# A change to a kernel

A Trainium2 kernel in Tile for eight cores. Each change is traced through the code before it is run; then its result is given, and at the end why.

## The inputs

From the reference program:

~~~python
kernel_name = 'mk_adj_resnorm_d1_adj_r2_e8f7cf'
~~~

The reference program's inputs, by name, type and shape, before any split over the cores:

~~~text
x: bfloat16 [32, 256, 384]
adj: bfloat16 [32, 256, 256]
L0_gnn_wq: bfloat16 [384, 384]
L0_gnn_bq: bfloat16 [384]
L0_gnn_wk: bfloat16 [384, 384]
L0_gnn_bk: bfloat16 [384]
L0_gnn_wv: bfloat16 [384, 384]
L0_gnn_bv: bfloat16 [384]
L0_gnn_wo: bfloat16 [384, 384]
L0_gnn_bo: bfloat16 [384]
L0_gnn_w1: bfloat16 [384, 1536]
L0_gnn_b1: bfloat16 [1536]
L0_gnn_w2: bfloat16 [1536, 384]
L0_gnn_b2: bfloat16 [384]
L0_gnn_alpha1: bfloat16 [384]
L0_gnn_gamma1: bfloat16 [384]
L0_gnn_alpha2: bfloat16 [384]
L0_gnn_gamma2: bfloat16 [384]
~~~

## The kernel

This version passes the check below.

~~~python
import concourse.bass as bass
from concourse import mybir
from concourse.libnrt import PhysicalAddress, get_fabric, logical_to_physical_core_id
BF = mybir.dt.bfloat16
F32 = mybir.dt.float32
ACT = mybir.ActivationFunctionType
ALU = mybir.AluOpType
NB, T, D, H, DH, F = 4, 256, 384, 8, 48, 1536
TOK = NB * T
SCALE = DH ** -0.5
def input_shard_spec():
    c = ("core_a", "core_b", "hbm")
    return {"x": (c, None, None), "adj": (c, None, None)}
def kernel(tc, ins, outs):
    nc = tc.nc
    out = outs[0]
    g = {k[7:]: v for k, v in ins.items() if k.startswith("L0_gnn_")}
    x, adj = ins["x"], ins["adj"]
    xf = x[:, :, :].rearrange("b t d -> (b t) d")
    with (
        tc.sbuf_pool(name="const", bufs=1) as cp,
        tc.sbuf_pool(name="work", bufs=2) as wp,
        tc.psum_pool(name="psA", bufs=2) as psA,
        tc.psum_pool(name="psB", bufs=2) as psB,
        tc.psum_pool(name="psT", bufs=2) as psT,
    ):
        xt = cp.tile([128, 8, D], BF, name="xt")
        wqk = wp.tile([128, 2, 3, D], BF, name="wqk", tag="pT")
        wq, wk = wqk[:, 0], wqk[:, 1]
        wv = cp.tile([128, 3, D], BF, name="wv")
        wo = cp.tile([128, 3, D], BF, name="wo")
        w1 = cp.tile([128, 3, F], BF, name="w1")
        w2 = cp.tile([128, 12, D], BF, name="w2")
        ad = wp.tile([128, NB, 2, T], BF, name="ad", tag="pT")
        R = cp.tile([8, 128], BF, name="R")
        R2 = cp.tile([18, 128], BF, name="R2")
        warm = cp.tile([128, 512], BF, name="warm")
        eps = cp.tile([128, 2], F32, name="eps")
        ident = cp.tile([128, 128], BF, name="ident")
        ones = cp.tile([128, 128], BF, name="ones")
        wqp = cp.tile([128, 3, H, 64], BF, name="wqp")
        wkp = cp.tile([128, 3, H, 64], BF, name="wkp")
        va = cp.tile([128, 8, H, 50], BF, name="va")
        mhalf = cp.tile([128, 2], F32, name="mhalf")
        kw = {k: g[k][:, :].rearrange("(c p) f -> p c f", p=128) for k in ("wq", "wk", "wv", "wo", "w1", "w2")}
        xk = xf.rearrange("(n p) d -> p n d", p=128)
        nc.vector.memset(warm[:], 0.0)
        nc.vector.memset(R[:], 0.0)
        nc.gpsimd.memset(ones[:], 1.0)
        nc.sync.dma_start(out=xt[:, 0:4], in_=xk[:, 0:4])
        nc.scalar.dma_start(out=wq, in_=kw["wq"])
        nc.sync.dma_start(out=wk, in_=kw["wk"])
        nc.gpsimd.affine_select(out=ident[:], in_=ones[:], compare_op=ALU.is_equal, fill=0.0,
                                base=0, pattern=[[-1, 128]], channel_multiplier=1)
        for i, v_ in enumerate(("bq", "bk")):
            nc.scalar.dma_start(out=R[4 * i:4 * i + 4, :].rearrange("q (j e) -> q j e", j=2)[:, :, 0:DH],
                                in_=g[v_][:].rearrange("(q j d) -> q j d", q=4, j=2))
        for (v_, a, n) in (("bv", 8, 3), ("gamma1", 11, 3), ("b1", 14, 12)):
            nc.gpsimd.dma_start(out=R2[a - 8:a - 8 + n, :], in_=g[v_][:].rearrange("(n p) -> n p", p=128))
        nc.sync.dma_start(out=wv[:], in_=kw["wv"])
        nc.sync.dma_start(out=ad[:, 0:2], in_=adj[0:2, :, :].rearrange("b (n p) k -> p b n k", p=128))
        nc.sync.dma_start(out=xt[:, 4:8], in_=xk[:, 4:8])
        nc.sync.dma_start(out=ad[:, 2:4], in_=adj[2:4, :, :].rearrange("b (n p) k -> p b n k", p=128))
        nc.sync.dma_start(out=wo[:], in_=kw["wo"])
        rows = {}
        def load_row(v_):
            t_ = cp.tile([128, D], BF, name="r_" + v_)
            nc.sync.dma_start(out=t_[:], in_=g[v_][:].unsqueeze(0).broadcast_to([128, D]))
            rows[v_] = t_
        for v_ in ("bo", "alpha1", "gamma1", "b2"):
            load_row(v_)
        nc.sync.dma_start(out=w1[:], in_=kw["w1"])
        for v_ in ("alpha2", "gamma2"):
            load_row(v_)
        nc.sync.dma_start(out=w2[:], in_=kw["w2"])
        nc.vector.memset(wqp[:, :, :, DH:64], 0.0)
        nc.vector.memset(wkp[:, :, :, DH:64], 0.0)
        nc.vector.memset(va[:, :, :, DH:DH + 1], 1.0)
        nc.vector.memset(mhalf[:], -0.5)
        nc.vector.memset(eps[:, 0:1], 1e-6)
        nc.vector.memset(eps[:, 1:2], 1e-5)
        nc.vector.tensor_copy(wqp[:, :, :, 0:DH], wq.rearrange("p c (h e) -> p c h e", h=H))
        nc.vector.tensor_copy(wkp[:, :, :, 0:DH], wk.rearrange("p c (h e) -> p c h e", h=H))
        cols = cp.tile([128, 8], F32, name="cols")
        cols2 = cp.tile([128, 18], F32, name="cols2")
        bqs = cp.tile([128, 4], F32, name="bqs")
        bvb = cp.tile([128, 3, 128], BF, name="bvb")
        def warm_up(k):
            pw = psA.tile([128, 2, 512], F32, name="s")
            for i in range(k):
                nc.tensor.matmul(pw[:, i % 2, :], warm[:, 0:128], warm[:], start=True, stop=True)
        def columns1():
            ptr = psT.tile([128, 8], BF, name="tp")
            nc.tensor.transpose(ptr[:], R[:], ident[0:8, 0:8])
            nc.vector.tensor_copy(cols[:], ptr[:])
            nc.vector.tensor_scalar(bqs[:], cols[:, 0:4], SCALE, None, ALU.mult)
        def columns2():
            ptr = psT.tile([128, 18], BF, name="tp")
            nc.tensor.transpose(ptr[:], R2[:], ident[0:18, 0:18])
            nc.vector.tensor_copy(cols2[:], ptr[:])
            nc.vector.tensor_copy(bvb[:], ptr[:, 0:3].unsqueeze(2).broadcast_to([128, 3, 128]))
        qT = [cp.tile([128, 4, 512], BF, name=f"qT{i}") for i in range(2)]
        kT = [cp.tile([128, 4, 512], BF, name=f"kT{i}") for i in range(2)]
        ea = [cp.tile([128, 2, T], BF, name=f"ea{b}") for b in range(NB)]
        sums = cp.tile([128, 8, H], F32, name="sums")
        xT = [cp.tile([128, 3, 512], BF, name=f"xT{i}") for i in range(2)]
        x1T = [cp.tile([128, 3, 512], BF, name=f"x1T{i}") for i in range(2)]
        x1b = [cp.tile([128, D], BF, name=f"x1b{i}") for i in range(8)]
        xb = [cp.tile([128, D], BF, name=f"xb{i}") for i in range(8)]
        xg = [cp.tile([128, D], BF, name=f"xg{i}") for i in range(8)]
        every = cp.tile([128, 56, D], BF, name="every")
        mine = cp.tile([128, 8, D], BF, name="mine")
        rbo = cp.tile([128, D], BF, name="rbo")
        g1b = cp.tile([128, D], BF, name="g1b")
        def rstd(ssq, n, scale, eps):
            v_ = wp.tile([128, n], F32, name="rv")
            nc.gpsimd.tensor_scalar(v_[:], ssq, scale, eps, ALU.mult, ALU.add)
            r_ = wp.tile([128, n], F32, name="rr")
            nc.gpsimd.tensor_tensor(r_[:], v_[:], mhalf[:, 0:n], ALU.pow)
            return r_
        def rstd_act(ssq, scale, which):
            v_ = wp.tile([128, 1], F32, name="rv")
            nc.scalar.activation(v_[:], ssq, ACT.Sqrt, bias=eps[:, which:which + 1], scale=scale)
            r_ = wp.tile([128, 1], F32, name="rr")
            nc.vector.reciprocal(r_[:], v_[:])
            return r_
        def x_transpose(n):
            pt = psT.tile([128, 3, 128], BF, name="tp")
            for c in range(3):
                nc.tensor.transpose(pt[:, c, :], xt[:, n, c * 128:(c + 1) * 128], ident[:])
            dst = xT[n // 4][:, :, (n % 4) * 128:(n % 4 + 1) * 128]
            if n % 2:
                nc.scalar.copy(dst, pt[:])
            else:
                nc.vector.tensor_copy(dst, pt[:])
        def adj_transpose(b):
            pa = psT.tile([128, 2, 2, 128], BF, name="tp")
            for kt in range(2):
                for qt in range(2):
                    nc.tensor.transpose(pa[:, kt, qt, :], ad[:, b, qt, kt * 128:(kt + 1) * 128], ident[:])
            nc.scalar.activation(ea[b][:], pa[:].rearrange("p k n t -> p k (n t)"), ACT.Exp)
        def qk(hf, pr, evacuate=True):
            ps = psA.tile([128, 2, 512], F32, name="s")
            for i, w_ in enumerate((wqp, wkp)):
                for c in range(3):
                    nc.tensor.matmul(ps[:, i, :], w_[:, c, 2 * pr:2 * pr + 2, :].rearrange("p h e -> p (h e)"),
                                     xT[hf][:, c, :], start=(c == 0), stop=(c == 2))
            if evacuate:
                qk_evacuate(hf, pr, ps)
            return ps
        def qk_evacuate(hf, pr, ps):
            nc.scalar.activation(qT[hf][:, pr], ps[:, 0, :], ACT.Identity, bias=bqs[:, pr:pr + 1], scale=SCALE)
            nc.vector.tensor_scalar(kT[hf][:, pr], ps[:, 1, :], cols[:, 4 + pr:5 + pr], None, ALU.add)
        def vproj(n):
            ps = psB.tile([128, D], F32, name="mm")
            for c in range(3):
                nc.tensor.matmul(ps[:], xT[n // 4][:, c, (n % 4) * 128:(n % 4 + 1) * 128], wv[:, c, :],
                                 start=(c == 0), stop=(c == 2))
            nc.vector.tensor_copy(va[:, n, :, 0:DH], ps[:].rearrange("p (h e) -> p h e", h=H))
        pTs = {}
        def scores(b, pr):
            o = b % 2 * T
            if pr == 0:
                pTs[b] = wp.tile([128, H, 2, T], BF, name="pT", tag="pT")
            ps = psA.tile([128, 2, 512], F32, name="s")
            for kt in range(2):
                for j in range(2):
                    nc.tensor.matmul(ps[:, j, kt * 256:(kt + 1) * 256],
                                     kT[b // 2][64 * j:64 * j + 64, pr, o + kt * 128:o + kt * 128 + 128],
                                     qT[b // 2][64 * j:64 * j + 64, pr, o:o + T], start=True, stop=True)
            e_ = wp.tile([128, 2, 512], BF, name="e_")
            nc.scalar.activation(e_[:], ps[:], ACT.Exp)
            nc.vector.tensor_tensor(pTs[b][:, 2 * pr:2 * pr + 2].rearrange("p j k t -> p j (k t)"), e_[:],
                                    ea[b][:].rearrange("p k t -> p (k t)").unsqueeze(1).broadcast_to([128, 2, 512]),
                                    ALU.mult)
        ctxs, xns = {}, {}
        def pv(n):
            b, qt = n // 2, n % 2
            pc = psB.tile([128, H, 49], F32, name="mm")
            for h in range(H):
                for kt in range(2):
                    nc.tensor.matmul(pc[:, h, :], pTs[b][:, h, kt, qt * 128:(qt + 1) * 128],
                                     va[:, 2 * b + kt, h, 0:49], start=(kt == 0), stop=(kt == 1))
            nc.vector.tensor_copy(sums[:, n, :], pc[:, :, 48])
            rs = wp.tile([128, H], F32, name="rs")
            nc.vector.reciprocal(rs[:], sums[:, n, :])
            ctxs[n] = wp.tile([128, H, DH], BF, name="ctx")
            nc.vector.tensor_tensor(ctxs[n][:], pc[:, :, 0:DH], rs[:].unsqueeze(2).broadcast_to([128, H, DH]), ALU.mult)
        def ctx_transpose(n):
            pt = psT.tile([128, 3, 128], BF, name="tp")
            c2 = ctxs[n][:].rearrange("p h e -> p (h e)")
            for c in range(3):
                nc.tensor.transpose(pt[:, c, :], c2[:, c * 128:(c + 1) * 128], ident[:])
            ctxs[n] = wp.tile([128, 3, 128], BF, name="ctxT")
            nc.scalar.copy(ctxs[n][:], pt[:])
        def wo_norm(n):
            po = psB.tile([128, D], F32, name="mm")
            for c in range(3):
                nc.tensor.matmul(po[:], ctxs[n][:, c, :], wo[:, c, :], start=(c == 0), stop=(c == 2))
            y = wp.tile([128, D], BF, name="y")
            nc.vector.tensor_tensor(y[:], po[:], xb[n][:], ALU.add)
            sq = wp.tile([128, D], BF, name="sq")
            ssq = wp.tile([128, 1], F32, name="ssq")
            nc.scalar.activation(sq[:], y[:], ACT.Square, accum_out=ssq[:])
            r_ = rstd(ssq[:], 1, 1.0 / D, 1e-6)
            xns[n] = wp.tile([128, D], BF, name="xn")
            nc.vector.scalar_tensor_tensor(xns[n][:], y[:], r_[:], rows["alpha1"][:], ALU.mult, ALU.mult)
            nc.gpsimd.tensor_tensor(x1b[n][:], xns[n][:], g1b[:], ALU.add)
        def x1_transpose(n):
            pt = psT.tile([128, 3, 128], BF, name="tp")
            for c in range(3):
                nc.tensor.transpose(pt[:, c, :], xns[n][:, c * 128:(c + 1) * 128], ident[:])
            nc.vector.tensor_tensor(x1T[n // 4][:, :, (n % 4) * 128:(n % 4 + 1) * 128], pt[:],
                                    cols2[:, 3:6].unsqueeze(2).broadcast_to([128, 3, 128]), ALU.add)
        hTs = {}
        def ff1(gr, part):
            w = 256 if gr else 512
            k = 1024 // w
            if part == 0:
                hTs[gr] = wp.tile([128, 12, w], BF, name="hT", tag="hT")
            src = x1T[1][:, :, (gr - 1) * 256:gr * 256] if gr else x1T[0][:]
            ps = psA.tile([128, k, w], F32, name="s")
            for j in range(k):
                m = k * part + j
                for c in range(3):
                    nc.tensor.matmul(ps[:, j, :], w1[:, c, m * 128:(m + 1) * 128], src[:, c],
                                     start=(c == 0), stop=(c == 2))
                nc.scalar.activation(hTs[gr][:, m, :], ps[:, j, :], ACT.Silu, bias=cols2[:, 6 + m:7 + m])
        def residual_g(n):
            nc.gpsimd.tensor_tensor(xg[n][:], xt[:, n], rows["gamma2"][:], ALU.add)
        def ff2(n):
            residual_g(n)
            gr, i = (n // 2 - 1, n % 2) if n > 3 else (0, n)
            pz = psB.tile([128, D], F32, name="mm")
            for m in range(12):
                nc.tensor.matmul(pz[:], hTs[gr][:, m, i * 128:(i + 1) * 128], w2[:, m, :], start=(m == 0), stop=(m == 11))
            y2 = wp.tile([128, D], BF, name="y2")
            nc.vector.tensor_tensor(y2[:], pz[:], x1b[n][:], ALU.add)
            sq = wp.tile([128, D], BF, name="sq")
            ssq = wp.tile([128, 1], F32, name="ssq")
            nc.scalar.activation(sq[:], y2[:], ACT.Square, accum_out=ssq[:])
            r_ = rstd_act(ssq[:], 1.0 / D, 0) if n > 5 else rstd(ssq[:], 1, 1.0 / D, 1e-6)
            v1 = wp.tile([128, D], BF, name="v1")
            nc.vector.tensor_tensor(v1[:], y2[:], rows["alpha2"][:], ALU.mult)
            v = wp.tile([128, D], BF, name="v")
            nc.vector.scalar_tensor_tensor(v[:], v1[:], r_[:], xg[n][:], ALU.mult, ALU.add)
            st = wp.tile([128, 6], F32, name="st")
            nc.vector.bn_stats(st[:], v[:])
            mv = wp.tile([128, 2], F32, name="mv")
            nc.vector.bn_aggr(mv[:], st[:])
            r2 = rstd_act(mv[:, 1:2], 1.0, 1) if n > 5 else rstd(mv[:, 1:2], 1, 1.0, 1e-5)
            nc.vector.tensor_scalar(mine[:, n, :], v[:], mv[:, 0:1], r2[:], ALU.subtract, ALU.mult)
        def row_const():
            pr_ = psB.tile([128, D], F32, name="mm")
            for c in range(3):
                nc.tensor.matmul(pr_[:], bvb[:, c, :], wo[:, c, :], start=(c == 0), stop=(c == 2))
            nc.vector.tensor_tensor(rbo[:], pr_[:], rows["bo"][:], ALU.add)
            nc.gpsimd.tensor_tensor(g1b[:], rows["gamma1"][:], rows["b2"][:], ALU.add)
        def residual_b(n):
            nc.gpsimd.tensor_tensor(xb[n][:], xt[:, n], rbo[:], ALU.add)
        steps = """
        WU12 XT0 XT1 XT2 XT3 QC AT0 QK01 S00 QK02 S01 AT1 QK03 S02 VP0 S03 VP1 S10 VP2 S11 VP3 S12 AT2 AT3 S13
        RC RB0 RB1 XT4 XT5 PV0 XT6 PV1 XT7 QK10 CT0 CT1 RB2 RB3 QK11 WO0 WO1 PV2 QK12 PV3 XN0 QK13 XN1 CT2 CT3 VP4 WO2
        VP5 WO3 VP6 VP7 XN2 XN3 FA00 FA01 FA02 FA03 FA04 FA05 RB4 RB5
        S20 S21 FB0 S22 S23 S30 FB1 PV4 S31 PV5 S32 CT4 FB2 CT5 S33 WO4 PV6 WO5 PV7 FB3 CT6 CT7 RB6 RB7 XN4 XN5 WO6 WO7
        FA10 FA11 XN6 FA12 XN7 FB4 FB5 FA20 FA21 FA22 FB6 FB7
        """.split()
        def qk_first():
            ps = qk(0, 0, False)
            columns1()
            columns2()
            qk_evacuate(0, 0, ps)
        call = dict(QC=qk_first, WU=warm_up, XT=x_transpose, AT=adj_transpose, QK=qk, S=scores, VP=vproj, PV=pv, CT=ctx_transpose, WO=wo_norm,
                    XN=x1_transpose, FA=ff1, FB=ff2, RC=row_const, RB=residual_b, RG=residual_g)
        def run(names):
            for st_ in names:
                k = st_.rstrip("0123456789")
                arg = st_[len(k):]
                call[k](*([int(arg)] if k == "WU" else (int(c) for c in arg)))
        ov = out[:, :, :].rearrange("(r b) (t p) d -> r p (b t) d", b=NB, p=128)
        fabric = get_fabric()
        pieces = ((0, 2), (2, 4), (4, 5), (5, 6), (6, 7), (7, 8))
        def exchange(cc, which):
            for arm in tc.SwitchCoreId([mybir.EngineType.Pool, mybir.EngineType.SP]):
                rank = arm.logical % 8
                first = arm.logical - rank
                def address(r):
                    return PhysicalAddress.from_phys(logical_to_physical_core_id(first + r, arm.node_id_4),
                                                     node_id=arm.node_id_4)
                def mask(r):
                    me, to = address(r), address(0)
                    return fabric.reachable_engines(me.rid, int(me.se_id), to.rid, int(to.se_id))
                for gi in which:
                    lo, hi = pieces[gi]
                    w = hi - lo
                    if rank:
                        to = address(0)
                        cc.remote_dma(every[:, lo * 7 + (rank - 1) * w: lo * 7 + rank * w, :], mine[:, lo:hi, :],
                                      remote_sem=cc.sems[gi], pid=to.pnc, routing_id=to.rid, dma_engine_mask=mask(rank))
                    else:
                        nc.sync.dma_start(out=ov[0, :, lo:hi], in_=mine[:, lo:hi, :])
                        if gi == 0:
                            cc.wait_entry_barrier(synchronizes=[every[:]])
                        cc.wait_inc(cc.sems[gi], sum(bin(mask(r)).count("1") for r in range(1, 8)), acquire=[every[:]])
                        got = every[:, lo * 7:hi * 7].rearrange("p (r t) d -> p r t d", t=w)
                        for t in range(w):
                            nc.sync.dma_start(out=ov[1:8, :, lo + t].rearrange("r p d -> p r d"), in_=got[:, :, t])
        cut1 = steps.index("XN4")
        with tc.collective(replica_groups=[list(range(8))], shared_outs=[every[:]], sems=len(pieces)) as cc:
            run(steps[:cut1])
            exchange(cc, [0, 1])
            run(steps[cut1:])
            exchange(cc, [2, 3, 4, 5])
~~~

## The check

Each version is built for the chip and then run in the instruction-level simulator with its race detector on. The run must end, and the outputs must be finite and agree with the reference within bounds. A version can fail by a data race, a semaphore race, a deadlock, NaN or inf, wrong values, a read of memory that it has not written, or a refusal by the build. The simulator fills memory that was never written with NaN and refuses most reads of bytes that still belong to an earlier tile. Tile gives a tile its slot at its first write; tiles of one tag take their slots in the order in which the code first writes them, while other ready work may be reordered; a deadlock over slots is found when the kernel is built.

## Change 1, to the kernel above

~~~diff
--- before.py
+++ after.py
@@ -1,4 +1,3 @@
-import concourse.bass as bass
 from concourse import mybir
 from concourse.libnrt import PhysicalAddress, get_fabric, logical_to_physical_core_id
 BF = mybir.dt.bfloat16
@@ -8,6 +7,122 @@
 NB, T, D, H, DH, F = 4, 256, 384, 8, 48, 1536
 TOK = NB * T
 SCALE = DH ** -0.5
+ORDERED = {mybir.EngineType.PE, mybir.EngineType.Activation, mybir.EngineType.DVE, mybir.EngineType.Pool}
+class Op:
+    pass
+class Schedule:
+    def __init__(self):
+        self.ops, self.spec, self.tiles, self.arrival, self.order = [], {}, {}, {}, []
+    def op(self, eng, dur, fn, reads, writes, uses=(), table=None, boost=0):
+        o = Op()
+        o.eng, o.dur, o.fn, o.reads, o.writes, o.table, o.boost = eng, dur, fn, list(reads), list(writes), table, boost
+        o.temps = [k for k in dict.fromkeys([*reads, *writes, *uses])]
+        self.ops.append(o)
+    def arrange(self, tables):
+        ops = self.ops
+        writers, users = {}, {}
+        for i, o in enumerate(ops):
+            o.i = i
+            o.temps = [k for k in o.temps if k in self.spec]
+            for k in o.temps:
+                users.setdefault(k, []).append(i)
+            for k in o.writes:
+                writers.setdefault(k, []).append(i)
+        for o in ops:
+            o.pre = {w for k in o.reads for w in writers.get(k, ()) if w != o.i}
+            o.ready0 = max([self.arrival.get(k, 0) for k in o.reads] + [0])
+        for a, b in zip(tables, tables[1:]):
+            last = [o.i for o in ops if o.table == a]
+            for o in ops:
+                if o.table == b:
+                    o.pre |= set(last)
+        post = [[] for _ in ops]
+        for o in ops:
+            for p in o.pre:
+                post[p].append(o.i)
+        for o in ops:
+            o.rank = None
+        def rank(i):
+            o = ops[i]
+            if o.rank is None:
+                o.rank = o.dur + 100 + o.boost + max([rank(j) for j in post[i]] + [0])
+            return o.rank
+        for o in ops:
+            rank(o.i)
+        free = {o.eng: 0 for o in ops}
+        end = [None] * len(ops)
+        held, left = {}, {k: len(u) for k, u in users.items()}
+        freed = {}
+        todo = set(range(len(ops)))
+        waiting = {i: len(ops[i].pre) for i in todo}
+        avail = {i for i in todo if not waiting[i]}
+        loaded = tables[0]
+        while todo:
+            best = {}
+            for i in avail:
+                o = ops[i]
+                t = max([free[o.eng], o.ready0] + [end[p] + (60 if ops[p].eng == o.eng else 110) for p in o.pre])
+                need = {}
+                for k in o.temps:
+                    if k not in held:
+                        tag, bufs = self.spec[k][3:5]
+                        need.setdefault(tag, []).append(bufs)
+                blocked = False
+                for tag, l in need.items():
+                    hist = freed.setdefault(tag, [])
+                    for extra in range(len(l)):
+                        j = len(hist) + extra - l[0]
+                        if j >= 0:
+                            if j >= len(hist) or hist[j][0] is None:
+                                blocked = True
+                            else:
+                                t = max(t, hist[j][0] + 110)
+                if blocked:
+                    continue
+                if o.table and o.table != loaded:
+                    t += 1300
+                best.setdefault(o.eng, []).append((t, -o.rank, i))
+            choice = None
+            for eng, l in best.items():
+                t0 = min(l)[0]
+                c = min((r, t, i) for t, r, i in l if t <= t0 + 60)
+                if choice is None or c[1] < choice[0]:
+                    choice = (c[1], c[2])
+            if choice is None:
+                raise RuntimeError("no operation can be placed")
+            t, i = choice
+            o = ops[i]
+            if o.table:
+                loaded = o.table
+            for k in o.temps:
+                if k not in held:
+                    cell = [None]
+                    held[k] = cell
+                    freed[self.spec[k][3]].append(cell)
+            end[i] = free[o.eng] = t + o.dur
+            o.start = t
+            for k in o.temps:
+                left[k] -= 1
+                if not left[k]:
+                    held[k][0] = max(end[u] for u in users[k])
+            self.order.append(i)
+            todo.discard(i)
+            avail.discard(i)
+            for j in post[i]:
+                waiting[j] -= 1
+                if not waiting[j]:
+                    avail.add(j)
+        self.length = max(end)
+    def position(self, key):
+        return next(n for n, i in enumerate(self.order) if key in self.ops[i].writes)
+    def emit(self, a, b):
+        for i in self.order[a:b]:
+            o = self.ops[i]
+            for k in o.temps:
+                if k not in self.tiles:
+                    pool, shape, dt, tag, bufs = self.spec[k]
+                    self.tiles[k] = pool.tile(shape, dt, name="t_" + k.replace(".", "_"), tag=tag, bufs=bufs)
+            o.fn()
 def input_shard_spec():
     c = ("core_a", "core_b", "hbm")
     return {"x": (c, None, None), "adj": (c, None, None)}
@@ -79,26 +194,10 @@
         nc.vector.memset(mhalf[:], -0.5)
         nc.vector.memset(eps[:, 0:1], 1e-6)
         nc.vector.memset(eps[:, 1:2], 1e-5)
-        nc.vector.tensor_copy(wqp[:, :, :, 0:DH], wq.rearrange("p c (h e) -> p c h e", h=H))
-        nc.vector.tensor_copy(wkp[:, :, :, 0:DH], wk.rearrange("p c (h e) -> p c h e", h=H))
         cols = cp.tile([128, 8], F32, name="cols")
         cols2 = cp.tile([128, 18], F32, name="cols2")
         bqs = cp.tile([128, 4], F32, name="bqs")
         bvb = cp.tile([128, 3, 128], BF, name="bvb")
-        def warm_up(k):
-            pw = psA.tile([128, 2, 512], F32, name="s")
-            for i in range(k):
-                nc.tensor.matmul(pw[:, i % 2, :], warm[:, 0:128], warm[:], start=True, stop=True)
-        def columns1():
-            ptr = psT.tile([128, 8], BF, name="tp")
-            nc.tensor.transpose(ptr[:], R[:], ident[0:8, 0:8])
-            nc.vector.tensor_copy(cols[:], ptr[:])
-            nc.vector.tensor_scalar(bqs[:], cols[:, 0:4], SCALE, None, ALU.mult)
-        def columns2():
-            ptr = psT.tile([128, 18], BF, name="tp")
-            nc.tensor.transpose(ptr[:], R2[:], ident[0:18, 0:18])
-            nc.vector.tensor_copy(cols2[:], ptr[:])
-            nc.vector.tensor_copy(bvb[:], ptr[:, 0:3].unsqueeze(2).broadcast_to([128, 3, 128]))
         qT = [cp.tile([128, 4, 512], BF, name=f"qT{i}") for i in range(2)]
         kT = [cp.tile([128, 4, 512], BF, name=f"kT{i}") for i in range(2)]
         ea = [cp.tile([128, 2, T], BF, name=f"ea{b}") for b in range(NB)]
@@ -112,171 +211,234 @@
         mine = cp.tile([128, 8, D], BF, name="mine")
         rbo = cp.tile([128, D], BF, name="rbo")
         g1b = cp.tile([128, D], BF, name="g1b")
-        def rstd(ssq, n, scale, eps):
-            v_ = wp.tile([128, n], F32, name="rv")
-            nc.gpsimd.tensor_scalar(v_[:], ssq, scale, eps, ALU.mult, ALU.add)
-            r_ = wp.tile([128, n], F32, name="rr")
-            nc.gpsimd.tensor_tensor(r_[:], v_[:], mhalf[:, 0:n], ALU.pow)
-            return r_
-        def rstd_act(ssq, scale, which):
-            v_ = wp.tile([128, 1], F32, name="rv")
-            nc.scalar.activation(v_[:], ssq, ACT.Sqrt, bias=eps[:, which:which + 1], scale=scale)
-            r_ = wp.tile([128, 1], F32, name="rr")
-            nc.vector.reciprocal(r_[:], v_[:])
-            return r_
+        sch = Schedule()
+        op, tl = sch.op, sch.tiles
+        PE, AC, DV, PO = "PE", "ACT", "DVE", "POOL"
+        def temp(key, pool, shape, dt, tag, bufs):
+            sch.spec[key] = (pool, shape, dt, tag, bufs)
+        for k, t in dict(x0=3300, wq=4100, wk=5000, R=6200, ad0=7700, wv=6900, x1=8800, ad1=9500, wo=10400, R2=10500,
+                         bo=11000, alpha1=11300, gamma1=11600, b2=11900, w1=15500, alpha2=16000, gamma2=16400,
+                         w2=20000).items():
+            sch.arrival[k] = t
+        def matmuls(lst):
+            for dst, l, r, st, sp in lst:
+                nc.tensor.matmul(dst, l, r, start=st, stop=sp)
+        def warm_up(k):
+            temp("warm", psA, [128, 2, 512], F32, "s", 2)
+            op(PE, 4000, lambda: matmuls([(tl["warm"][:, i % 2, :], warm[:, 0:128], warm[:], True, True)
+                                          for i in range(k)]), (), ["warm"], boost=1e9)
+        def setup():
+            op(DV, 369, lambda: nc.vector.tensor_copy(wqp[:, :, :, 0:DH], wq.rearrange("p c (h e) -> p c h e", h=H)),
+               ["wq"], ["wqp"])
+            op(DV, 369, lambda: nc.vector.tensor_copy(wkp[:, :, :, 0:DH], wk.rearrange("p c (h e) -> p c h e", h=H)),
+               ["wk"], ["wkp"])
+            temp("c1", psT, [128, 8], BF, "tp", 2)
+            op(PE, 30, lambda: nc.tensor.transpose(tl["c1"][:], R[:], ident[0:8, 0:8]), ["R"], ["c1"])
+            def f():
+                nc.vector.tensor_copy(cols[:], tl["c1"][:])
+                nc.vector.tensor_scalar(bqs[:], cols[:, 0:4], SCALE, None, ALU.mult)
+            op(DV, 200, f, ["c1"], ["cols"])
+            temp("c2", psT, [128, 18], BF, "tp", 2)
+            op(PE, 30, lambda: nc.tensor.transpose(tl["c2"][:], R2[:], ident[0:18, 0:18]), ["R2"], ["c2"])
+            def f2():
+                nc.vector.tensor_copy(cols2[:], tl["c2"][:])
+                nc.vector.tensor_copy(bvb[:], tl["c2"][:, 0:3].unsqueeze(2).broadcast_to([128, 3, 128]))
+            op(DV, 600, f2, ["c2"], ["cols2"])
+            temp("rc", psB, [128, D], F32, "mm", 2)
+            op(PE, 576, lambda: matmuls([(tl["rc"][:], bvb[:, c, :], wo[:, c, :], c == 0, c == 2) for c in range(3)]),
+               ["cols2", "wo"], ["rc"])
+            op(DV, 469, lambda: nc.vector.tensor_tensor(rbo[:], tl["rc"][:], rows["bo"][:], ALU.add), ["rc", "bo"], ["rbo"])
+            op(PO, 864, lambda: nc.gpsimd.tensor_tensor(g1b[:], rows["gamma1"][:], rows["b2"][:], ALU.add),
+               ["gamma1", "b2"], ["g1b"])
         def x_transpose(n):
-            pt = psT.tile([128, 3, 128], BF, name="tp")
-            for c in range(3):
-                nc.tensor.transpose(pt[:, c, :], xt[:, n, c * 128:(c + 1) * 128], ident[:])
+            t = f"xt{n}"
+            temp(t, psT, [128, 3, 128], BF, "tp", 2)
+            def f():
+                for c in range(3):
+                    nc.tensor.transpose(tl[t][:, c, :], xt[:, n, c * 128:(c + 1) * 128], ident[:])
+            op(PE, 192, f, [f"x{n // 4}"], [t])
             dst = xT[n // 4][:, :, (n % 4) * 128:(n % 4 + 1) * 128]
             if n % 2:
-                nc.scalar.copy(dst, pt[:])
+                op(AC, 371, lambda: nc.scalar.copy(dst, tl[t][:]), [t], [f"xT{n}"])
             else:
-                nc.vector.tensor_copy(dst, pt[:])
+                op(DV, 265, lambda: nc.vector.tensor_copy(dst, tl[t][:]), [t], [f"xT{n}"])
+            op(PO, 864, lambda: nc.gpsimd.tensor_tensor(xb[n][:], xt[:, n], rbo[:], ALU.add), [f"x{n // 4}", "rbo"], [f"xb{n}"])
+            op(PO, 864, lambda: nc.gpsimd.tensor_tensor(xg[n][:], xt[:, n], rows["gamma2"][:], ALU.add),
+               [f"x{n // 4}", "gamma2"], [f"xg{n}"])
         def adj_transpose(b):
-            pa = psT.tile([128, 2, 2, 128], BF, name="tp")
-            for kt in range(2):
-                for qt in range(2):
-                    nc.tensor.transpose(pa[:, kt, qt, :], ad[:, b, qt, kt * 128:(kt + 1) * 128], ident[:])
-            nc.scalar.activation(ea[b][:], pa[:].rearrange("p k n t -> p k (n t)"), ACT.Exp)
-        def qk(hf, pr, evacuate=True):
-            ps = psA.tile([128, 2, 512], F32, name="s")
-            for i, w_ in enumerate((wqp, wkp)):
+            t = f"at{b}"
+            temp(t, psT, [128, 2, 2, 128], BF, "tp", 2)
+            def f():
+                for kt in range(2):
+                    for qt in range(2):
+                        nc.tensor.transpose(tl[t][:, kt, qt, :], ad[:, b, qt, kt * 128:(kt + 1) * 128], ident[:])
+            op(PE, 256, f, [f"ad{b // 2}"], [t])
+            op(AC, 478, lambda: nc.scalar.activation(ea[b][:], tl[t][:].rearrange("p k n t -> p k (n t)"), ACT.Exp),
+               [t], [f"ea{b}"], table="exp")
+        def qk(hf, pr):
+            t = f"qk{hf}{pr}"
+            temp(t, psA, [128, 2, 512], F32, "s", 2)
+            for i, (w_, k) in enumerate(((wqp, "wqp"), (wkp, "wkp"))):
+                op(PE, 768, lambda i=i, w_=w_: matmuls([
+                    (tl[t][:, i, :], w_[:, c, 2 * pr:2 * pr + 2, :].rearrange("p h e -> p (h e)"), xT[hf][:, c, :],
+                     c == 0, c == 2) for c in range(3)]), [f"xT{n}" for n in range(4 * hf, 4 * hf + 4)] + [k], [t, f"{t}.{i}"])
+            op(AC, 571, lambda: nc.scalar.activation(qT[hf][:, pr], tl[t][:, 0, :], ACT.Identity, bias=bqs[:, pr:pr + 1],
+                                                     scale=SCALE), [f"{t}.0", "cols"], [f"qT{hf}{pr}"], uses=[t])
+            op(DV, 658, lambda: nc.vector.tensor_scalar(kT[hf][:, pr], tl[t][:, 1, :], cols[:, 4 + pr:5 + pr], None,
+                                                        ALU.add), [f"{t}.1", "cols"], [f"kT{hf}{pr}"], uses=[t])
+        def vproj(n):
+            t = f"v{n}"
+            temp(t, psB, [128, D], F32, "mm", 2)
+            op(PE, 576, lambda: matmuls([(tl[t][:], xT[n // 4][:, c, (n % 4) * 128:(n % 4 + 1) * 128], wv[:, c, :],
+                                          c == 0, c == 2) for c in range(3)]), [f"xT{n}", "wv"], [t])
+            op(DV, 465, lambda: nc.vector.tensor_copy(va[:, n, :, 0:DH], tl[t][:].rearrange("p (h e) -> p h e", h=H)),
+               [t], [f"va{n}"])
+        def scores(b, pr):
+            t, e, p = f"s{b}{pr}", f"e{b}{pr}", f"pT{b}"
+            o = b % 2 * T
+            temp(t, psA, [128, 2, 512], F32, "s", 2)
+            temp(e, wp, [128, 2, 512], BF, "e_", 2)
+            temp(p, wp, [128, H, 2, T], BF, "pT", 2)
+            q_, k_ = qT[b // 2], kT[b // 2]
+            op(PE, 280, lambda: matmuls([
+                (tl[t][:, j, kt * 256:(kt + 1) * 256], k_[64 * j:64 * j + 64, pr, o + kt * 128:o + kt * 128 + 128],
+                 q_[64 * j:64 * j + 64, pr, o:o + T], True, True) for kt in range(2) for j in range(2)]),
+               [f"qT{b // 2}{pr}", f"kT{b // 2}{pr}"], [t])
+            op(AC, 904, lambda: nc.scalar.activation(tl[e][:], tl[t][:], ACT.Exp), [t], [e], table="exp")
+            op(DV, 602, lambda: nc.vector.tensor_tensor(
+                tl[p][:, 2 * pr:2 * pr + 2].rearrange("p j k t -> p j (k t)"), tl[e][:],
+                ea[b][:].rearrange("p k t -> p (k t)").unsqueeze(1).broadcast_to([128, 2, 512]), ALU.mult),
+               [e, f"ea{b}"], [p])
+        def rstd(src, key, out, scale, e, act):
+            temp("v" + out, wp, [128, 1], F32, "rv", 4)
+            temp(out, wp, [128, 1], F32, "rr", 4)
+            v_ = "v" + out
+            if act:
+                op(AC, 188, lambda: nc.scalar.activation(tl[v_][:], src(), ACT.Sqrt, bias=eps[:, e:e + 1], scale=scale),
+                   [key], [v_], table="sqrt")
+                op(DV, 75, lambda: nc.vector.reciprocal(tl[out][:], tl[v_][:]), [v_], [out])
+            else:
+                def f():
+                    nc.gpsimd.tensor_scalar(tl[v_][:], src(), scale, (1e-6, 1e-5)[e], ALU.mult, ALU.add)
+                    nc.gpsimd.tensor_tensor(tl[out][:], tl[v_][:], mhalf[:, 0:1], ALU.pow)
+                op(PO, 700, f, [key], [out], uses=[v_])
+        def square_sum(y, q, w):
+            temp("q" + w, wp, [128, D], BF, "sq", 2)
+            temp(w, wp, [128, 1], F32, "ssq", 4)
+            op(AC, 506, lambda: nc.scalar.activation(tl["q" + w][:], tl[y][:], ACT.Square, accum_out=tl[w][:]),
+               [y], ["q" + w, w])
+        def attend(n):
+            b, qt = n // 2, n % 2
+            p, pc, c_, ct, tp1, tp2, po, y, xn = (f"{k}{n}" for k in
+                                                  ("pT", "pc", "ctx", "ctxT", "tpa", "tpb", "po", "y", "xn"))
+            p = f"pT{b}"
+            temp(pc, psB, [128, H, 49], F32, "mm", 2)
+            temp(c_, wp, [128, H, DH], BF, "ctx", 3)
+            temp("rs" + c_, wp, [128, H], F32, "rs", 3)
+            op(PE, 700, lambda: matmuls([
+                (tl[pc][:, h, :], tl[p][:, h, kt, qt * 128:(qt + 1) * 128], va[:, 2 * b + kt, h, 0:49], kt == 0, kt == 1)
+                for h in range(H) for kt in range(2)]), [p, f"va{2 * b}", f"va{2 * b + 1}"], [pc])
+            def f():
+                rs = tl["rs" + c_]
+                nc.vector.tensor_copy(sums[:, n, :], tl[pc][:, :, 48])
+                nc.vector.reciprocal(rs[:], sums[:, n, :])
+                nc.vector.tensor_tensor(tl[c_][:], tl[pc][:, :, 0:DH], rs[:].unsqueeze(2).broadcast_to([128, H, DH]), ALU.mult)
+            op(DV, 800, f, [pc], [c_], uses=["rs" + c_])
+            temp(tp1, psT, [128, 3, 128], BF, "tp", 2)
+            temp(ct, wp, [128, 3, 128], BF, "ctxT", 3)
+            def f2():
+                c2 = tl[c_][:].rearrange("p h e -> p (h e)")
                 for c in range(3):
-                    nc.tensor.matmul(ps[:, i, :], w_[:, c, 2 * pr:2 * pr + 2, :].rearrange("p h e -> p (h e)"),
-                                     xT[hf][:, c, :], start=(c == 0), stop=(c == 2))
-            if evacuate:
-                qk_evacuate(hf, pr, ps)
-            return ps
-        def qk_evacuate(hf, pr, ps):
-            nc.scalar.activation(qT[hf][:, pr], ps[:, 0, :], ACT.Identity, bias=bqs[:, pr:pr + 1], scale=SCALE)
-            nc.vector.tensor_scalar(kT[hf][:, pr], ps[:, 1, :], cols[:, 4 + pr:5 + pr], None, ALU.add)
-        def vproj(n):
-            ps = psB.tile([128, D], F32, name="mm")
-            for c in range(3):
-                nc.tensor.matmul(ps[:], xT[n // 4][:, c, (n % 4) * 128:(n % 4 + 1) * 128], wv[:, c, :],
-                                 start=(c == 0), stop=(c == 2))
-            nc.vector.tensor_copy(va[:, n, :, 0:DH], ps[:].rearrange("p (h e) -> p h e", h=H))
-        pTs = {}
-        def scores(b, pr):
-            o = b % 2 * T
-            if pr == 0:
-                pTs[b] = wp.tile([128, H, 2, T], BF, name="pT", tag="pT")
-            ps = psA.tile([128, 2, 512], F32, name="s")
-            for kt in range(2):
-                for j in range(2):
-                    nc.tensor.matmul(ps[:, j, kt * 256:(kt + 1) * 256],
-                                     kT[b // 2][64 * j:64 * j + 64, pr, o + kt * 128:o + kt * 128 + 128],
-                                     qT[b // 2][64 * j:64 * j + 64, pr, o:o + T], start=True, stop=True)
-            e_ = wp.tile([128, 2, 512], BF, name="e_")
-            nc.scalar.activation(e_[:], ps[:], ACT.Exp)
-            nc.vector.tensor_tensor(pTs[b][:, 2 * pr:2 * pr + 2].rearrange("p j k t -> p j (k t)"), e_[:],
-                                    ea[b][:].rearrange("p k t -> p (k t)").unsqueeze(1).broadcast_to([128, 2, 512]),
-                                    ALU.mult)
-        ctxs, xns = {}, {}
-        def pv(n):
-            b, qt = n // 2, n % 2
-            pc = psB.tile([128, H, 49], F32, name="mm")
-            for h in range(H):
-                for kt in range(2):
-                    nc.tensor.matmul(pc[:, h, :], pTs[b][:, h, kt, qt * 128:(qt + 1) * 128],
-                                     va[:, 2 * b + kt, h, 0:49], start=(kt == 0), stop=(kt == 1))
-            nc.vector.tensor_copy(sums[:, n, :], pc[:, :, 48])
-            rs = wp.tile([128, H], F32, name="rs")
-            nc.vector.reciprocal(rs[:], sums[:, n, :])
-            ctxs[n] = wp.tile([128, H, DH], BF, name="ctx")
-            nc.vector.tensor_tensor(ctxs[n][:], pc[:, :, 0:DH], rs[:].unsqueeze(2).broadcast_to([128, H, DH]), ALU.mult)
-        def ctx_transpose(n):
-            pt = psT.tile([128, 3, 128], BF, name="tp")
-            c2 = ctxs[n][:].rearrange("p h e -> p (h e)")
-            for c in range(3):
-                nc.tensor.transpose(pt[:, c, :], c2[:, c * 128:(c + 1) * 128], ident[:])
-            ctxs[n] = wp.tile([128, 3, 128], BF, name="ctxT")
-            nc.scalar.copy(ctxs[n][:], pt[:])
-        def wo_norm(n):
-            po = psB.tile([128, D], F32, name="mm")
-            for c in range(3):
-                nc.tensor.matmul(po[:], ctxs[n][:, c, :], wo[:, c, :], start=(c == 0), stop=(c == 2))
-            y = wp.tile([128, D], BF, name="y")
-            nc.vector.tensor_tensor(y[:], po[:], xb[n][:], ALU.add)
-            sq = wp.tile([128, D], BF, name="sq")
-            ssq = wp.tile([128, 1], F32, name="ssq")
-            nc.scalar.activation(sq[:], y[:], ACT.Square, accum_out=ssq[:])
-            r_ = rstd(ssq[:], 1, 1.0 / D, 1e-6)
-            xns[n] = wp.tile([128, D], BF, name="xn")
-            nc.vector.scalar_tensor_tensor(xns[n][:], y[:], r_[:], rows["alpha1"][:], ALU.mult, ALU.mult)
-            nc.gpsimd.tensor_tensor(x1b[n][:], xns[n][:], g1b[:], ALU.add)
-        def x1_transpose(n):
-            pt = psT.tile([128, 3, 128], BF, name="tp")
-            for c in range(3):
-                nc.tensor.transpose(pt[:, c, :], xns[n][:, c * 128:(c + 1) * 128], ident[:])
-            nc.vector.tensor_tensor(x1T[n // 4][:, :, (n % 4) * 128:(n % 4 + 1) * 128], pt[:],
-                                    cols2[:, 3:6].unsqueeze(2).broadcast_to([128, 3, 128]), ALU.add)
-        hTs = {}
-        def ff1(gr, part):
-            w = 256 if gr else 512
+                    nc.tensor.transpose(tl[tp1][:, c, :], c2[:, c * 128:(c + 1) * 128], ident[:])
+            op(PE, 192, f2, [c_], [tp1])
+            op(AC, 371, lambda: nc.scalar.copy(tl[ct][:], tl[tp1][:]), [tp1], [ct])
+            temp(po, psB, [128, D], F32, "mm", 2)
+            temp(y, wp, [128, D], BF, "y", 3)
+            op(PE, 576, lambda: matmuls([(tl[po][:], tl[ct][:, c, :], wo[:, c, :], c == 0, c == 2) for c in range(3)]),
+               [ct, "wo"], [po])
+            op(DV, 469, lambda: nc.vector.tensor_tensor(tl[y][:], tl[po][:], xb[n][:], ALU.add), [po, f"xb{n}"], [y])
+            square_sum(y, None, f"ssa{n}")
+            rstd(lambda: tl[f"ssa{n}"][:], f"ssa{n}", f"ra{n}", 1.0 / D, 0, False)
+            temp(xn, wp, [128, D], BF, "xn", 3)
+            op(DV, 529, lambda: nc.vector.scalar_tensor_tensor(tl[xn][:], tl[y][:], tl[f"ra{n}"][:], rows["alpha1"][:],
+                                                               ALU.mult, ALU.mult), [y, f"ra{n}", "alpha1"], [xn])
+            op(PO, 864, lambda: nc.gpsimd.tensor_tensor(x1b[n][:], tl[xn][:], g1b[:], ALU.add), [xn, "g1b"], [f"x1b{n}"])
+            temp(tp2, psT, [128, 3, 128], BF, "tp", 2)
+            def f3():
+                for c in range(3):
+                    nc.tensor.transpose(tl[tp2][:, c, :], tl[xn][:, c * 128:(c + 1) * 128], ident[:])
+            op(PE, 192, f3, [xn], [tp2])
+            op(DV, 469, lambda: nc.vector.tensor_tensor(
+                x1T[n // 4][:, :, (n % 4) * 128:(n % 4 + 1) * 128], tl[tp2][:],
+                cols2[:, 3:6].unsqueeze(2).broadcast_to([128, 3, 128]), ALU.add), [tp2, "cols2"], [f"x1T{n}"])
+        GROUPS = ((0, 1, 2, 3), (4, 5), (6, 7))
+        def ff1(gr):
+            w = 128 * len(GROUPS[gr])
             k = 1024 // w
-            if part == 0:
-                hTs[gr] = wp.tile([128, 12, w], BF, name="hT", tag="hT")
+            h = f"hT{gr}"
+            temp(h, wp, [128, 12, w], BF, "hT", 2)
             src = x1T[1][:, :, (gr - 1) * 256:gr * 256] if gr else x1T[0][:]
-            ps = psA.tile([128, k, w], F32, name="s")
-            for j in range(k):
-                m = k * part + j
-                for c in range(3):
-                    nc.tensor.matmul(ps[:, j, :], w1[:, c, m * 128:(m + 1) * 128], src[:, c],
-                                     start=(c == 0), stop=(c == 2))
-                nc.scalar.activation(hTs[gr][:, m, :], ps[:, j, :], ACT.Silu, bias=cols2[:, 6 + m:7 + m])
-        def residual_g(n):
-            nc.gpsimd.tensor_tensor(xg[n][:], xt[:, n], rows["gamma2"][:], ALU.add)
+            for m in range(12):
+                t = f"f{gr}_{m // k}"
+                if m % k == 0:
+                    temp(t, psA, [128, k, w], F32, "s", 2)
+                op(PE, 3 * w // 2, lambda m=m, t=t: matmuls([
+                    (tl[t][:, m % k, :], w1[:, c, m * 128:(m + 1) * 128], src[:, c], c == 0, c == 2) for c in range(3)]),
+                   [f"x1T{n}" for n in GROUPS[gr]] + ["w1"], [f"{t}.{m}"], uses=[t])
+                op(AC, 571 if w == 512 else 358, lambda m=m, t=t: nc.scalar.activation(
+                    tl[h][:, m, :], tl[t][:, m % k, :], ACT.Silu, bias=cols2[:, 6 + m:7 + m]),
+                   [f"{t}.{m}", "cols2"], [h, f"{h}.{m}"], uses=[t], table="silu")
         def ff2(n):
-            residual_g(n)
-            gr, i = (n // 2 - 1, n % 2) if n > 3 else (0, n)
-            pz = psB.tile([128, D], F32, name="mm")
-            for m in range(12):
-                nc.tensor.matmul(pz[:], hTs[gr][:, m, i * 128:(i + 1) * 128], w2[:, m, :], start=(m == 0), stop=(m == 11))
-            y2 = wp.tile([128, D], BF, name="y2")
-            nc.vector.tensor_tensor(y2[:], pz[:], x1b[n][:], ALU.add)
-            sq = wp.tile([128, D], BF, name="sq")
-            ssq = wp.tile([128, 1], F32, name="ssq")
-            nc.scalar.activation(sq[:], y2[:], ACT.Square, accum_out=ssq[:])
-            r_ = rstd_act(ssq[:], 1.0 / D, 0) if n > 5 else rstd(ssq[:], 1, 1.0 / D, 1e-6)
-            v1 = wp.tile([128, D], BF, name="v1")
-            nc.vector.tensor_tensor(v1[:], y2[:], rows["alpha2"][:], ALU.mult)
-            v = wp.tile([128, D], BF, name="v")
-            nc.vector.scalar_tensor_tensor(v[:], v1[:], r_[:], xg[n][:], ALU.mult, ALU.add)
-            st = wp.tile([128, 6], F32, name="st")
-            nc.vector.bn_stats(st[:], v[:])
-            mv = wp.tile([128, 2], F32, name="mv")
-            nc.vector.bn_aggr(mv[:], st[:])
-            r2 = rstd_act(mv[:, 1:2], 1.0, 1) if n > 5 else rstd(mv[:, 1:2], 1, 1.0, 1e-5)
-            nc.vector.tensor_scalar(mine[:, n, :], v[:], mv[:, 0:1], r2[:], ALU.subtract, ALU.mult)
-        def row_const():
-            pr_ = psB.tile([128, D], F32, name="mm")
-            for c in range(3):
-                nc.tensor.matmul(pr_[:], bvb[:, c, :], wo[:, c, :], start=(c == 0), stop=(c == 2))
-            nc.vector.tensor_tensor(rbo[:], pr_[:], rows["bo"][:], ALU.add)
-            nc.gpsimd.tensor_tensor(g1b[:], rows["gamma1"][:], rows["b2"][:], ALU.add)
-        def residual_b(n):
-            nc.gpsimd.tensor_tensor(xb[n][:], xt[:, n], rbo[:], ALU.add)
-        steps = """
-        WU12 XT0 XT1 XT2 XT3 QC AT0 QK01 S00 QK02 S01 AT1 QK03 S02 VP0 S03 VP1 S10 VP2 S11 VP3 S12 AT2 AT3 S13
-        RC RB0 RB1 XT4 XT5 PV0 XT6 PV1 XT7 QK10 CT0 CT1 RB2 RB3 QK11 WO0 WO1 PV2 QK12 PV3 XN0 QK13 XN1 CT2 CT3 VP4 WO2
-        VP5 WO3 VP6 VP7 XN2 XN3 FA00 FA01 FA02 FA03 FA04 FA05 RB4 RB5
-        S20 S21 FB0 S22 S23 S30 FB1 PV4 S31 PV5 S32 CT4 FB2 CT5 S33 WO4 PV6 WO5 PV7 FB3 CT6 CT7 RB6 RB7 XN4 XN5 WO6 WO7
-        FA10 FA11 XN6 FA12 XN7 FB4 FB5 FA20 FA21 FA22 FB6 FB7
-        """.split()
-        def qk_first():
-            ps = qk(0, 0, False)
-            columns1()
-            columns2()
-            qk_evacuate(0, 0, ps)
-        call = dict(QC=qk_first, WU=warm_up, XT=x_transpose, AT=adj_transpose, QK=qk, S=scores, VP=vproj, PV=pv, CT=ctx_transpose, WO=wo_norm,
-                    XN=x1_transpose, FA=ff1, FB=ff2, RC=row_const, RB=residual_b, RG=residual_g)
-        def run(names):
-            for st_ in names:
-                k = st_.rstrip("0123456789")
-                arg = st_[len(k):]
-                call[k](*([int(arg)] if k == "WU" else (int(c) for c in arg)))
+            gr = 0 if n < 4 else n // 2 - 1
+            i = n if n < 4 else n % 2
+            h, pz, y2, v1, v, st, mv = f"hT{gr}", f"pz{n}", f"y2{n}", f"va2_{n}", f"vv{n}", f"st{n}", f"mv{n}"
+            temp(pz, psB, [128, D], F32, "mm", 2)
+            for q in range(3):
+                op(PE, 768, lambda q=q: matmuls([(tl[pz][:], tl[h][:, m, i * 128:(i + 1) * 128], w2[:, m, :], m == 0, m == 11)
+                                                 for m in range(4 * q, 4 * q + 4)]),
+                   [f"{h}.{m}" for m in range(4 * q, 4 * q + 4)] + ["w2"] + ([f"{pz}.{q - 1}"] if q else []),
+                   [f"{pz}.{q}"], uses=[pz, h])
+            for k, tag in ((y2, "y2"), (v1, "v1"), (v, "v")):
+                temp(k, wp, [128, D], BF, tag, 2)
+            act = n > 5
+            op(DV, 469, lambda: nc.vector.tensor_tensor(tl[y2][:], tl[pz][:], x1b[n][:], ALU.add),
+               [f"{pz}.2", f"x1b{n}"], [y2], uses=[pz])
+            square_sum(y2, None, f"ssb{n}")
+            rstd(lambda: tl[f"ssb{n}"][:], f"ssb{n}", f"rb{n}", 1.0 / D, 0, act)
+            op(DV, 269, lambda: nc.vector.tensor_tensor(tl[v1][:], tl[y2][:], rows["alpha2"][:], ALU.mult), [y2, "alpha2"], [v1])
+            op(DV, 529, lambda: nc.vector.scalar_tensor_tensor(tl[v][:], tl[v1][:], tl[f"rb{n}"][:], xg[n][:], ALU.mult, ALU.add),
+               [v1, f"rb{n}", f"xg{n}"], [v])
+            temp(st, wp, [128, 6], F32, "st", 2)
+            temp(mv, wp, [128, 2], F32, "mv", 3)
+            def f():
+                nc.vector.bn_stats(tl[st][:], tl[v][:])
+                nc.vector.bn_aggr(tl[mv][:], tl[st][:])
+            op(DV, 670, f, [v], [mv], uses=[st])
+            rstd(lambda: tl[mv][:, 1:2], mv, f"rl{n}", 1.0, 1, act)
+            op(DV, 290, lambda: nc.vector.tensor_scalar(mine[:, n, :], tl[v][:], tl[mv][:, 0:1], tl[f"rl{n}"][:],
+                                                        ALU.subtract, ALU.mult), [v, mv, f"rl{n}"], [f"mine{n}"],
+               boost=(8 - n) * 2500)
+        warm_up(12)
+        setup()
+        for n in range(8):
+            x_transpose(n)
+        for b in range(NB):
+            adj_transpose(b)
+        for hf in range(2):
+            for pr in range(4):
+                qk(hf, pr)
+        for n in range(8):
+            vproj(n)
+        for b in range(NB):
+            for pr in range(4):
+                scores(b, pr)
+        for n in range(8):
+            attend(n)
+        for gr in range(3):
+            ff1(gr)
+        for n in range(8):
+            ff2(n)
+        sch.arrange(tables=("exp", "silu", "sqrt"))
         ov = out[:, :, :].rearrange("(r b) (t p) d -> r p (b t) d", b=NB, p=128)
         fabric = get_fabric()
         pieces = ((0, 2), (2, 4), (4, 5), (5, 6), (6, 7), (7, 8))
@@ -305,9 +467,12 @@
                         got = every[:, lo * 7:hi * 7].rearrange("p (r t) d -> p r t d", t=w)
                         for t in range(w):
                             nc.sync.dma_start(out=ov[1:8, :, lo + t].rearrange("r p d -> p r d"), in_=got[:, :, t])
-        cut1 = steps.index("XN4")
+        groups = (([0], "mine1"), ([1], "mine3"), ([2, 3], "mine5"), ([4, 5], "mine7"))
         with tc.collective(replica_groups=[list(range(8))], shared_outs=[every[:]], sems=len(pieces)) as cc:
-            run(steps[:cut1])
-            exchange(cc, [0, 1])
-            run(steps[cut1:])
-            exchange(cc, [2, 3, 4, 5])
+            done = 0
+            for which, key in groups:
+                end = sch.position(key) + 1
+                with tc.manual_schedule(engines=ORDERED):
+                    sch.emit(done, end)
+                done = end
+                exchange(cc, which)
~~~

### Trace

1. The diff, in order.
 - It drops `import concourse.bass as bass` and adds `ORDERED`, `Op` and `Schedule`.
 - It turns the compute helpers into closures registered with `op`, and the wqp/wkp copies move into `setup`.
 - Tags keep their pools. ctx, ctxT, y, xn, rs and mv get 3 buffers; rv, rr and ssq get 4; the others stay at 2.
 - `qk` is split into two PE operations per tile, and `ff2` into three.
 - xb and xg adds are registered in `x_transpose`.
 - `steps` and `run` go. Emission follows `sch.order`, in four pieces under `tc.manual_schedule(engines=ORDERED)`.
 - `exchange` is called four times: [0], [1], [2,3], [4,5].

2. Names. `bass.` is not used in either version, so the lost import costs nothing. `tl` is `sch.tiles`, filled in `emit` before `o.fn()`. Loop lambdas bind `i=i, w_=w_`, `m=m, t=t` and `q=q`; the rest close over per-call arguments.

3. Could emission put a read before its write? Each closure's reads are compared with its key list.
 - `f2` writes cols2 and bvb under "cols2"; rc reads "cols2", and Silu lists "cols2".
 - bqs is written under "cols", which both evacuations of a qk tile list.
 - pv lists `pT{b}`, whose writers are four multiplies, and both va tiles.
 - y lists po and `xb{n}`. v lists v1, `rb{n}` and `xg{n}`. mine lists v, mv and `rl{n}`.
 - pz third q lists h.4q to h.4q+3, w2 and the preceding third.
 `o.pre = {w for k in o.reads for w in writers.get(k, ())...}` places all of them earlier.

4. Does `arrange` loop? Table edges run exp to silu to sqrt. No exp operation reads a silu result, and sqrt serves only n = 6, 7. The graph is acyclic, so `rank` terminates.

5. Can "no operation can be placed" be raised? A cycle through mm, ctx, tp and ctxT needs blocked pc, ctx, tpa and ctxT tiles of `attend` at the same time, which looks unlikely. pz0 and pz1 may hold both mm slots, but the silus they await need only s slots. v1 of 6 and 7 may wait for sqrt, while the remaining silus need no v1. No closed loop is found.

6. Does `position("mine1")` include mine0? The boost `(8 - n) * 2500` propagates backwards through rank, so pz0, v and rl of tile 0 win ties on each engine over tile 1. Pairs 2/3, 4/5 and 6/7 have the same symmetry. mine7 has the smallest boost and ends the order. Each exchange therefore reads rows already emitted.

7. PSUM. psA 2 × 2 banks, psB 2 × 1 and psT 2 × 1 make 8. The thirds of pz use `m == 0` as the only start; other matmuls between them use other tiles, so no start clears that bank. In groups of width 256 two m share a bank, but each group is complete before the next start. ACT reading beside a PE write there is serialised by Tile's bank tracking.

8. SBUF, in bytes per partition.
 - Const: xt 6144, wv+wo 4608, w1+w2 18432, R/R2/warm/ident/ones 2048, wqp+wkp 6144, va 6400, rows 4608, bvb 768, qT+kT 16384, ea 4096, sums 256, xT+x1T 12288, x1b+xb+xg 18432, every 43008, mine 6144, rbo+g1b 1536. Subtotal 151296. With eps, mhalf, cols, cols2 and bqs at 224 padded to 32: 151520.
 - The small group in that list is R 256, R2 256, warm 1024, ident 256, ones 256 = 2048, which agrees.
 - Work: pT 16384, e_ 4096, hT 24576, four tags of 3 × 768 = 9216, four of 2 × 768 = 6144, small tags 640. Sum 61056.
 - Total 212576. The Trainium skill's SBUF page gives about 208 KiB usable. It fits with about 250 bytes left, which is thin.

9. Tag pT is the place the scheduler does not model. `wqk` and `ad` take both slots first, while `Schedule` believes pT0 and pT1 start free. pT0 follows wqk: its first multiply depends on qk, hence on both copies. pT1 needs either the slot of ad, after all four adjacency transposes, or that of pT0.

10. Where does the order put at2 and at3? Warm ends at 4000. The qk00/qk01 matmuls run from about 6009 to 9081 and c1 follows. at0, v0 and at1 run near 9110 to 10200. qk02/qk03 fill PE to about 13320. From about 14340 ACT is saturated by score exponentials of 904 each. xt4 to xt7 outrank at2 and at3, and xt5 waits for ACT while holding a tp slot. So at2 and at3 likely come after the first multiply of pT1, near 19300.

11. Does that lock? DVE would stop at that multiply. ACT goes on until both e_ slots hold unmultiplied tiles. PE has pv0 (about 18935) and pv1 next, ahead of xt6 by rank. pv0 and pv1 read pT0, whose multiplies precede on DVE. Their mm slots come from v3 and rc; the evacuation of rc into rbo sits before the blocked multiply by this estimate. After pv1, pT0 releases a slot, and slots come from a free pool, so pT1 can take it. pT2 then takes the slot of ad. No cycle closes when only each engine's own order is fixed, as `engines=ORDERED` reads.

12. A doubt remains. If the builder allocated strictly in global emission order, pT1 would precede every release and the build would report a deadlock. The printed lines do not show `manual_schedule`, and the hand schedule is approximate.

13. Exchange. Four `SwitchCoreId` passes keep the same sems: `cc.sems[gi]` is used once per piece. The entry barrier stays at `gi == 0`, first in the first call. Rank 0 waits only for sends by the others, which do not wait on rank 0's results. The mine rows are not rewritten.

14. Engine legality. Pool operations touch SBUF only (rbo, xt, xn, g1b, ssq, mv). The PSUM inputs are read by ACT and DVE, with at most one PSUM tensor each.

15. Forecast: data dependences, rows per exchange, banks and space all hold. The riskiest new access is the first multiply of pT1 against `ad`, which shares tag "pT". It is let through by pv0 and pv1 freeing pT0 without needing that multiply. A pass is more likely than not, with a slot deadlock at build as the main alternative.

Verdict before the run: it passes the check (chance of passing: 57 in 100).

### Result

The version deadlocked.

~~~text
concourse.bass_interp.DeadlockException: Deadlock detected!
Tile t_pT1_387 (needed by I-388, InstTensorTensor from kernel.py::308) is waiting for a slot of tag 'pT' of pool 'work' (bufs=2); all of that tag's slots are held by ad_115, t_pT0_329.
Tile t_e12_406 (needed by I-407, InstActivation from kernel.py::307) is waiting for a slot of tag 'e_' of pool 'work' (bufs=2); all of that tag's slots are held by t_e10_373, t_e11_394.
Tile t_pc0_423 (needed by I-424, InstMatmult from kernel.py::225) is waiting for a slot of tag 'mm' of pool 'psB' (bufs=2); all of that tag's slots are held by t_rc_382, t_v5_366.
If the tiles on a line above must be live at the same time, raise bufs= for their tag or give some of them another tag.
Core 0, ins I-404, InstTensorTensor from kernel.py::250 deadlocked waiting for instruction I-388, InstTensorTensor from kernel.py::308 to start in instruction I-404
Core 0, ins I-408, InstTensorTensor from kernel.py::308 deadlocked waiting for instruction I-404, InstTensorTensor from kernel.py::250 to start in instruction I-408
Core 0, ins I-414, InstTensorCopy from kernel.py::264 deadlocked waiting for instruction I-408, InstTensorTensor from kernel.py::308 to start in instruction I-414
Core 0, ins I-415, InstTensorTensor from kernel.py::265 deadlocked waiting for instruction I-404, InstTensorTensor from kernel.py::250 to complete in instruction I-415
Core 0, ins I-417, InstActivation from kernel.py::307 deadlocked waiting for instruction I-407, InstActivation from kernel.py::307 to start in instruction I-417
Core 0, ins I-418, InstTensorTensor from kernel.py::308 deadlocked waiting for instruction I-407, InstActivation from kernel.py::307 to complete in instruction I-418
Core 0, ins I-418, InstTensorTensor from kernel.py::308 deadlocked waiting for instruction I-414, InstTensorCopy from kernel.py::264 to start in instruction I-418
[cut]
~~~

## Trying a fix

The message has tag pT full with `ad_115` and `t_pT0_329` when I-388, the first multiply of pT1, needs a slot. `ad` frees its slot only after all four adjacency transposes, and pT0 only after pv0 and pv1. On DVE, I-404, the `rbo` add at line 250, stands behind I-388, so `t_rc_382` keeps an mm slot. `t_v5_366` keeps the other, and pc0 of pv0 cannot start. Step 11 put the `rbo` add before I-388 and was wrong there. The e_ line follows from I-388: e10 and e11 stay unmultiplied. The change's `Schedule` counts two free pT slots and never sees `ad`. A repair can take `ad` off that tag without new space. Tag hT serves, since the table edges put every silu after every exp. The message is cut.

~~~diff
--- before.py
+++ after.py
@@ -147,5 +147,5 @@
         w1 = cp.tile([128, 3, F], BF, name="w1")
         w2 = cp.tile([128, 12, D], BF, name="w2")
-        ad = wp.tile([128, NB, 2, T], BF, name="ad", tag="pT")
+        ad = wp.tile([128, NB, 2, T], BF, name="ad", tag="hT")
         R = cp.tile([8, 128], BF, name="R")
         R2 = cp.tile([18, 128], BF, name="R2")
~~~

pT0 takes the slot beside `wqk`, and pT1 takes that of `wqk`, whose two copies precede every qk in the order. `ad` needs 4096 bytes in an hT slot of 12288, so the total stays 212576. hT0 takes the free hT slot, hT1 that of `ad`, whose readers all come before the first silu. The other tags are modelled in emission order. What remains is a hidden fault in the exchange order or the thin space margin. Chance of passing: 85 in 100.

The patched version passed the check.

The run confirms that taking `ad` off tag pT cures the fault for the check; the patched version was not run on a chip. The edge to silu already put `ad`'s readers before hT0, so no order or space is given up. Moving `ad` was one repair and not the only one: an edge in `o.pre` from the adjacency transposes to the first pT1 multiply would also put the release before the write. `wqk` and `ad` stay outside the model. "whose two copies precede every qk in the order" is too strong: the first three matmuls of a qk tile list only `wqp`. Both copies do precede every score multiply.

## Why change 1 failed

A tile waits for a slot while later work on its engine waits behind it; the message shows both. The printed lines do not show what keeps the last transposes of `ad` and the evacuation of v5 from running; that the transposes stand behind pv0 on PE, and that evacuation behind I-388 on DVE, is inferred. Under `engines=ORDERED` a release must therefore not depend on work placed behind the waiting write, and `Schedule` checks that only for tiles in `sch.spec`. The old kernel shared the tag but did not fix engine orders, so AT2 and AT3 could run ahead of S10's multiply.

On a chip. The build stops while the instructions are being ordered, so no program exists and nothing reaches a chip.

The trace in hindsight. Step 9 found the place and step 10 the late at2 and at3. Step 11 went wrong: "the evacuation of rc into rbo sits before the blocked multiply by this estimate". That rested on guessed times. The run's "mm" holders are also not its "v3 and rc". The v5 tile is numbered before pT1, so v5 was placed before the blocked multiply, and step 11 left it out of the mm slots. Its conclusion that no cycle closes under fixed engine orders was therefore false.

The code offered a firmer test. `o.pre` and the "pT" history contain no edge from at2, at3, pv0 or the `rbo` add to the first pT1 multiply, so neither release was guaranteed before it. Step 11 treated an estimated position as that guarantee, and step 15 repeated it. Step 12 placed the remaining doubt in strict global allocation, although per-engine order already sufficed.

The same test passes for tag hT: the edge from exp to silu puts every adjacency transpose before the first write of hT0. The patched version rests on that edge.

To carry over. When a change fixes engine order from a hand-written slot model, list every tile of each tag, including those allocated outside the model. For each one, show from a dependence or from the emitted order itself, not from an estimated time, that its release depends on no work placed behind the write that waits for its slot.
